# A change to a kernel

A Trainium2 kernel in Tile for eight cores. Each change is traced through the code before it is run; then its result is given, and at the end why.

## The inputs

From the reference program:

~~~python
kernel_name = 'mk_audio_tower_d1_tok_audfeat512_r4_b992f4'
~~~

The reference program's inputs, by name, type and shape, before any split over the cores:

~~~text
x: bfloat16 [16, 750, 128]
L0_tok_q_w: bfloat16 [128, 128]
L0_tok_q_b: bfloat16 [128]
L0_tok_k_w: bfloat16 [128, 128]
L0_tok_k_b: bfloat16 [128]
L0_tok_v_w: bfloat16 [128, 128]
L0_tok_v_b: bfloat16 [128]
L0_tok_o_w: bfloat16 [128, 128]
L0_tok_o_b: bfloat16 [128]
L0_tok_ln1_g: bfloat16 [128]
L0_tok_ln1_b: bfloat16 [128]
L0_tok_f1_w: bfloat16 [128, 512]
L0_tok_f1_b: bfloat16 [512]
L0_tok_f2_w: bfloat16 [512, 128]
L0_tok_f2_b: bfloat16 [128]
L0_tok_ln2_g: bfloat16 [128]
L0_tok_ln2_b: bfloat16 [128]
L0_tok_conv_w: bfloat16 [128, 128, 3]
L0_tok_conv_b: bfloat16 [128]
L0_attn_attention_weights: bfloat16 [128, 128]
L0_ffn_Wr: bfloat16 [128, 8]
L0_ffn_br: bfloat16 [8]
L0_ffn_W1: bfloat16 [8, 128, 512]
L0_ffn_b1: bfloat16 [8, 512]
L0_ffn_W2: bfloat16 [8, 512, 128]
L0_ffn_b2: bfloat16 [8, 128]
~~~

## The kernel

This version passes the check below.

~~~python
import concourse.tile as tile
import concourse.bass as bass
from concourse import mybir
A = mybir.AluOpType
F = mybir.ActivationFunctionType
X = mybir.AxisListType
f32 = mybir.dt.float32
bf = mybir.dt.bfloat16
f16 = mybir.dt.float16
i32 = mybir.dt.int32
NB, L, D, H, KT = 2, 750, 128, 8, 150
C6, PT = 6, 125
NROW = H * KT
NT, RT = 10, 120
NE, HID = 8, 512
NSTEP, NARY = 6, 17
EPS = 1e-5
def input_shard_spec():
    return {"x": (("core_a", "core_b", "hbm"), None, None)}
def kernel(tc, ins, outs):
    nc = tc.nc
    out = outs[0]
    V, S, G, T = nc.vector, nc.scalar, nc.gpsimd, nc.tensor
    with tc.sbuf_pool(name="sb", bufs=1) as sp, tc.psum_pool(name="ps", bufs=1) as pp:
        def sb(shape, dt, name, tag=None, bufs=1):
            return sp.tile(shape, dt, name=name, tag=tag or name, bufs=bufs)
        turn = [0, 0]
        def big(b, dt=f32, w=None):
            if w is None:
                w = turn[b]
                turn[b] ^= 1
            return pp.tile([128, 1024 if dt != bf else 2048], dt, name=f"p{b}", tag=f"p{b}{w}", bufs=1)
        S.preload_act_table(F.Exp)
        ones = sb([128, 128], bf, "ones"); V.memset(ones[:], 1.0)
        wrm = sb([128, 512], bf, "wrm"); V.memset(wrm[:], 0.0)
        onesf = sb([128, 128], f32, "onesf"); V.memset(onesf[:], 1.0)
        wps = big(0)
        for _ in range(9):
            T.matmul(wps[:, :512], ones[:], wrm[:], start=True, stop=True)
        xt = []
        for b in range(NB):
            xt.append(sb([PT, C6, D], bf, f"xt{b}"))
        cols = sb([128, 12], bf, "cols")
        def col(eng, i, n):
            eng.dma_start(out=cols[:, i:i + 1], in_=ins["L0_tok_" + n].rearrange("(p o) -> p o", o=1))
        wq = sb([D, D], bf, "wq"); wk = sb([D, D], bf, "wk"); wv = sb([D, D], bf, "wv"); wo = sb([D, D], bf, "wo")
        browp = sb([128, 3, D], bf, "browp")
        brp = sb([128, NE], bf, "brp")
        eb1 = sb([128, HID], bf, "eb1")
        eb2 = sb([128, D], bf, "eb2")
        f1w = sb([D, 512], bf, "f1w"); f2w = sb([D, 4, D], bf, "f2w"); cwr = sb([D, D, 3], bf, "cwr")
        wa = sb([D, D], bf, "wa"); wr = sb([D, NE], bf, "wr")
        w1 = sb([D, NE, HID], bf, "w1"); w2 = sb([D, NE, 4, D], bf, "w2")
        sy = nc.sync
        sy.dma_start(out=xt[0][:], in_=ins["x"][0, :, :].rearrange("(p c) d -> p c d", c=C6))
        sy.dma_start(out=wq[:], in_=ins["L0_tok_q_w"][:, :])
        col(sy, 0, "q_b")
        sy.dma_start(out=xt[1][:], in_=ins["x"][1, :, :].rearrange("(p c) d -> p c d", c=C6))
        sy.dma_start(out=wk[:], in_=ins["L0_tok_k_w"][:, :])
        sy.dma_start(out=wv[:], in_=ins["L0_tok_v_w"][:, :])
        col(sy, 1, "k_b")
        col(sy, 2, "v_b")
        ident = sb([128, 128], bf, "ident")
        G.affine_select(out=ident[:], in_=ones[:], pattern=[[-1, 128]], compare_op=A.is_equal, fill=0.0, base=0, channel_multiplier=1)
        BOf = sb([128, 128], f32, "BOf"); BO = sb([128, 128], bf, "BO")
        G.affine_select(out=BOf[:], in_=onesf[:], pattern=[[-16, 8], [0, 16]], compare_op=A.is_ge, fill=0.0, base=0, channel_multiplier=1)
        G.affine_select(out=BOf[:], in_=BOf[:], pattern=[[16, 8], [0, 16]], compare_op=A.is_ge, fill=0.0, base=15, channel_multiplier=-1)
        V.tensor_copy(BO[:], BOf[:])
        gsum = sb([128, 8], f32, "gsum"); jc = sb([128, 2], f32, "jc")
        G.affine_select(out=gsum[:], in_=onesf[:, :8], pattern=[[-16, 8]], compare_op=A.is_ge, fill=0.0, base=0, channel_multiplier=1)
        G.iota(jc[:, 0:1], pattern=[[0, 1]], base=17, channel_multiplier=1, allow_small_or_imprecise_dtypes=True)
        V.reduce_sum(jc[:, 1:2], gsum[:], X.X)
        jcol = sb([128, 1], f32, "jcol")
        V.scalar_tensor_tensor(jcol[:], jc[:, 1:2], -16.0, jc[:, 0:1], A.mult, A.add)
        c0 = 1.00001 / KT
        wk_c = sb([128, NB, NSTEP], f32, "wk_c"); dk_c = sb([128, NB, NSTEP], f32, "dk_c"); t0_c = sb([128, NB], f32, "t0_c")
        for b, sg in ((0, 1.0), (1, -1.0)):
            for s in range(NSTEP):
                V.memset(wk_c[:, b, s:s + 1], sg * c0 * NARY ** -(s + 1))
                dd = (NARY ** -(s + 2) - NARY ** -(s + 1)) if s < NSTEP - 1 else -(NARY ** -(s + 1))
                V.tensor_scalar(dk_c[:, b, s:s + 1], jcol[:], sg * c0 * dd, None, A.mult)
            V.tensor_scalar(t0_c[:, b:b + 1], jcol[:], sg * c0 / NARY, None, A.mult)
        qb, kb, vb, ob, g1, b1, g2, b2 = [cols[:, i:i + 1] for i in range(8)]
        def halves(ps, n=375):
            return ps[:].rearrange("p (a b) -> p a b", b=512)[:, :, :n]
        st = [dict() for _ in range(NB)]
        for b in range(NB):
            d = st[b]
            tp = big(b, bf)
            for c in range(C6):
                T.transpose(tp[:, c * 128:c * 128 + PT], xt[b][:, c, :], ident[:PT, :PT])
            xT = sb([D, C6, PT], bf, f"xT{b}"); xs = sb([D, 1], f32, f"xs{b}")
            S.activation(xT[:], tp[:, :768].rearrange("p (c t) -> p c t", t=128)[:, :, :PT], F.Copy, accum_out=xs[:])
            xTf = xT[:].rearrange("p c t -> p (c t)")
            d.update(xT=xT, xTf=xTf)
            ps = big(b)
            for h in range(2):
                T.matmul(ps[:, h * 512:h * 512 + 375], wq[:], xTf[:, h * 375:(h + 1) * 375], start=True, stop=True)
            q2 = sb([D, L], f32, f"q2{b}", f"sq{b}")
            S.activation(q2[:].rearrange("p (a b) -> p a b", a=2), halves(ps), F.Square, bias=qb)
            rep = big(b)
            for h in range(2):
                T.matmul(rep[:, h * 512:h * 512 + 375], BOf[:], q2[:, h * 375:(h + 1) * 375], start=True, stop=True)
            qr = sb([D, L], f32, f"qr{b}"); qs = sb([D, 1], f32, f"qs{b}")
            S.activation(qr[:].rearrange("p (a b) -> p a b", a=2), halves(rep), F.Copy, accum_out=qs[:])
            wst = sb([128, NSTEP], f32, f"wst{b}"); dst = sb([128, NSTEP], f32, f"dst{b}")
            tt = sb([128, 1], f32, f"tt{b}")
            V.tensor_scalar(tt[:], t0_c[:, b:b + 1], qs[:], None, A.mult)
            V.tensor_scalar(wst[:], wk_c[:, b, :], qs[:], None, A.mult)
            V.tensor_scalar(dst[:], dk_c[:, b, :], qs[:], None, A.mult)
            d.update(qr=qr, wst=wst, dst=dst, tt=tt, xs=xs)
        pSb = [big(b, w=1) for b in range(NB)]
        for s in range(NSTEP):
            for b in range(NB):
                d = st[b]
                cnt = sb([128, 1], f32, f"cnt{b}"); ind = sb([128, 1], bf, f"ind{b}"); tpre = sb([128, 1], f32, f"tpre{b}")
                junk = sb([128, L], bf, f"junk{b}", f"junk{b}")
                if b == 0:
                    V.tensor_scalar(junk[:], d["qr"][:], d["tt"][:], 0.0, A.is_ge, A.add, accum_out=cnt[:])
                    thr = KT - 0.5
                else:
                    S.activation(junk[:], d["qr"][:], F.Sign, bias=d["tt"][:], accum_out=cnt[:])
                    thr = 2 * KT - L - 0.5
                V.tensor_tensor(tpre[:], d["tt"][:], d["dst"][:, s:s + 1], A.add)
                V.tensor_scalar(ind[:], cnt[:], thr, None, A.is_ge)
                pS = pSb[b]
                T.matmul(pS[:, s:s + 1], BO[:], ind[:], start=True, stop=True)
                tn = sb([128, 1], f32, f"tt{b}_{s}")
                V.scalar_tensor_tensor(tn[:], pS[:, s:s + 1], d["wst"][:, s:s + 1], tpre[:], A.mult, A.add)
                d["tt"] = tn
        for t_ in (browp, brp, eb1, eb2):
            G.memset(t_[:], 0.0)
        sy.dma_start(out=wo[:], in_=ins["L0_tok_o_w"][:, :])
        for i, n in enumerate(["o_b", "f2_b", "conv_b"]):
            sy.dma_start(out=browp[0:1, i, :], in_=ins["L0_tok_" + n][None, :])
        for i, n in ((3, "o_b"), (4, "ln1_g"), (5, "ln1_b"), (6, "ln2_g"), (7, "ln2_b")):
            col(sy, i, n)
        sy.dma_start(out=f1w[:], in_=ins["L0_tok_f1_w"][:, :])
        sy.dma_start(out=cols[:, 8:12], in_=ins["L0_tok_f1_b"].rearrange("(k p) -> p k", k=4))
        sy.dma_start(out=f2w[:], in_=ins["L0_tok_f2_w"].rearrange("(k p) d -> p k d", k=4))
        sy.dma_start(out=cwr[:], in_=ins["L0_tok_conv_w"][:, :, :])
        sy.dma_start(out=wa[:], in_=ins["L0_attn_attention_weights"][:, :])
        sy.dma_start(out=wr[:], in_=ins["L0_ffn_Wr"][:, :])
        sy.dma_start(out=brp[0:1, :], in_=ins["L0_ffn_br"][None, :])
        sy.dma_start(out=eb1[0:NE, :], in_=ins["L0_ffn_b1"][:, :])
        sy.dma_start(out=eb2[0:NE, :], in_=ins["L0_ffn_b2"][:, :])
        sy.dma_start(out=w1[:], in_=ins["L0_ffn_W1"].rearrange("e d h -> d e h"))
        sy.dma_start(out=w2[:], in_=ins["L0_ffn_W2"].rearrange("e (k p) o -> p e k o", k=4))
        sel = sb([128, 8], bf, "sel")
        G.affine_select(out=sel[:], in_=ones[:, :8], pattern=[[-16, 8]], compare_op=A.is_equal, fill=0.0, base=0, channel_multiplier=1)
        qmask = sb([128, 8], bf, "qmask"); V.tensor_copy(qmask[:], BOf[:].rearrange("p (g j) -> p g j", j=16)[:, :, 0])
        tri = sb([128, 128], bf, "tri")
        G.affine_select(out=tri[:], in_=ones[:], pattern=[[1, 128]], compare_op=A.is_ge, fill=0.0, base=0, channel_multiplier=-1)
        iotaS = sb([PT, KT, 8], bf, "iotaS")
        G.iota(iotaS[:], pattern=[[1, KT], [0, 8]], base=1, channel_multiplier=0, allow_small_or_imprecise_dtypes=True)
        m8a = sb([RT, 15, 8], f32, "m8a"); m8 = sb([RT, 8], f32, "m8")
        G.affine_select(out=m8a[:], in_=onesf[:RT, :120].rearrange("p (a h) -> p a h", h=8), pattern=[[-8, 15], [-1, 8]], compare_op=A.is_equal, fill=0.0, base=0, channel_multiplier=1)
        V.reduce_sum(m8[:], m8a[:].rearrange("p a h -> p h a"), X.X)
        ra = sb([RT, 15], f32, "ra"); rp = sb([RT, 1], f32, "rp"); rowid = sb([RT, NT], f32, "rowid")
        G.affine_select(out=ra[:], in_=onesf[:RT, :15], pattern=[[-8, 15]], compare_op=A.is_ge, fill=0.0, base=0, channel_multiplier=1)
        V.reduce_sum(rp[:], ra[:], X.X)
        G.iota(rowid[:], pattern=[[15, NT]], base=0, channel_multiplier=0, allow_small_or_imprecise_dtypes=True)
        V.tensor_scalar(rowid[:], rowid[:], rp[:], None, A.add)
        Cm = sb([128, 128], bf, "Cm")
        V.tensor_scalar(Cm[:], ident[:], 1.0 / 128, None, A.subtract)
        mhalf = sb([PT, C6], f32, "mhalf"); V.memset(mhalf[:], -0.5)
        ecode = sb([PT, NE], f32, "ecode")
        G.iota(ecode[:], pattern=[[-1, NE]], base=NE, channel_multiplier=0, allow_small_or_imprecise_dtypes=True)
        iotaD = sb([PT, NE, PT], f16, "iotaD")
        G.iota(iotaD[:], pattern=[[128, NE], [1, PT]], base=0, channel_multiplier=0, allow_small_or_imprecise_dtypes=True)
        iotaN = sb([PT, 128], f16, "iotaN")
        G.iota(iotaN[:], pattern=[[-1, 128]], base=NE, channel_multiplier=0, allow_small_or_imprecise_dtypes=True)
        pcol = sb([PT, 1], f32, "pcol")
        G.iota(pcol[:], pattern=[[0, 1]], base=128 * NE, channel_multiplier=1, allow_small_or_imprecise_dtypes=True)
        for b in range(NB):
            d = st[b]
            xT, xTf = d["xT"], d["xTf"]
            ps = big(b, w=0)
            for h in range(2):
                T.matmul(ps[:, h * 512:h * 512 + 375], wk[:], xTf[:, h * 375:(h + 1) * 375], start=True, stop=True)
            kT = sb([D, L], bf, f"kT{b}")
            S.activation(kT[:].rearrange("p (a b) -> p a b", a=2), halves(ps), F.Identity, bias=kb)
            xm = sb([D, 1], bf, f"xm{b}")
            V.tensor_scalar(xm[:], d["xs"][:], 1.0 / L, None, A.mult)
            ups = big(b, w=0)
            T.matmul(ups[:, 0:1], wv[:], xm[:], start=True, stop=True)
            ucol = sb([D, 1], f32, f"ucol{b}")
            V.tensor_tensor(ucol[:], ups[:, 0:1], vb, A.add)
            nxm = sb([D, 1], bf, f"nxm{b}")
            V.tensor_scalar(nxm[:], d["xs"][:], -1.0 / L, None, A.mult)
            qp = big(b, w=0)
            for c in range(C6):
                T.matmul(qp[:PT, c * 128:(c + 1) * 128], xT[:, c, :], wq[:], start=True, stop=True)
            qt = sb([PT, C6, D], bf, f"qt{b}")
            S.activation(qt[:].rearrange("p c d -> p (c d)"), qp[:PT, :768], F.Copy)
            vp = big(b, w=0)
            for c in range(C6):
                T.matmul(vp[:PT, c * 128:(c + 1) * 128], xT[:, c, :], wv[:], start=True, stop=False)
                T.matmul(vp[:PT, c * 128:(c + 1) * 128], nxm[:, 0:1].to_broadcast([D, PT]), wv[:], start=False, stop=True)
            va = sb([PT, C6, 132], bf, f"va{b}")
            V.memset(va[:, :, 128:129], 1.0)
            S.activation(va[:, :, 0:128], vp[:PT, :768].rearrange("p (c d) -> p c d", d=128), F.Copy)
            d.update(kT=kT, ucol=ucol, qt=qt, va=va)
        colf = sb([128, 12], f32, "colf"); V.tensor_copy(colf[:, 3:], cols[:, 3:])
        g1, g2 = colf[:, 4:5], colf[:, 6:7]
        ob2 = sb([128, 1], f32, "ob2"); V.tensor_tensor(ob2[:], ob, b2, A.add)
        woC = sb([D, D], bf, "woC"); f2C = sb([D, 4, D], bf, "f2C"); mws = sb([D, 5], f32, "mws")
        V.reduce_sum(mws[:, 0:1], wo[:], X.X)
        V.reduce_sum(mws[:, 1:5], f2w[:], X.X)
        V.tensor_scalar(mws[:], mws[:], 1.0 / D, None, A.mult)
        V.tensor_scalar(woC[:], wo[:], mws[:, 0:1], None, A.subtract)
        for k in range(4):
            V.tensor_scalar(f2C[:, k, :], f2w[:, k, :], mws[:, 1 + k:2 + k], None, A.subtract)
        mb = sb([128, 2], f32, "mb")
        V.reduce_sum(mb[:], browp[:, 0:2, :], X.X)
        V.tensor_scalar(mb[:], mb[:], 1.0 / D, None, A.mult)
        for k in range(2):
            V.tensor_scalar(browp[:, k, :], browp[:, k, :], mb[:, k:k + 1], None, A.subtract)
        cw = sb([D, 3, D], bf, "cw")
        cp = big(0, bf)
        for k in range(3):
            T.transpose(cp[:, k * 128:(k + 1) * 128], cwr[:, :, k], ident[:])
        V.tensor_copy(cw[:], cp[:, :384].rearrange("p (k d) -> p k d", k=3))
        def stage_c(b):
            d = st[b]
            mrow = sb([128, L], bf, f"mrow{b}", f"junk{b}")
            if b == 0:
                V.tensor_scalar(mrow[:], d["qr"][:], d["tt"][:], None, A.is_ge)
            else:
                V.tensor_scalar(mrow[:], d["qr"][:], d["tt"][:], 0.0, A.add, A.is_ge)
            mp = big(b)
            for c in range(C6):
                T.matmul(mp[:PT, c * 8:(c + 1) * 8], mrow[:, c * PT:(c + 1) * PT], sel[:], start=True, stop=True)
            mT = sb([PT, C6, 8], bf, f"mT{b}")
            V.tensor_copy(mT[:].rearrange("p c h -> p (c h)"), mp[:PT, :48])
            cum = big(b)
            mTf = mT[:].rearrange("p c h -> p (c h)")
            T.matmul(cum[:PT, 0:48], tri[:PT, :PT], mTf, start=True, stop=False)
            for dl in range(1, C6):
                T.matmul(cum[:PT, dl * 8:48], ones[:PT, :PT], mTf[:, 0:48 - dl * 8], start=False, stop=dl == C6 - 1)
            sv = sb([PT, C6, 8], bf, f"sv{b}")
            V.tensor_tensor(sv[:].rearrange("p c h -> p (c h)"), cum[:PT, 0:48], mTf, A.mult)
            Gm = sb([PT, C6, KT, 8], bf, f"Gm{b}", f"ex{b}")
            for c in range(0, C6, 2):
                V.tensor_tensor(Gm[:, c:c + 2], iotaS[:, None, :, :].to_broadcast([PT, 2, KT, 8]),
                                sv[:, c:c + 2, None, :].to_broadcast([PT, 2, KT, 8]), A.is_equal)
            g0, g1_ = big(b), big(b)
            for c in range(C6):
                for j in range(3):
                    dstp = g0[:, j * 512:j * 512 + 400] if j < 2 else g1_[:, 0:400]
                    T.matmul(dstp, d["qt"][:, c, :], Gm[:, c].rearrange("p s h -> p (s h)")[:, j * 400:(j + 1) * 400],
                             start=c == 0, stop=c == C6 - 1)
            Qb = sb([D, KT, 8], bf, f"Qb{b}")
            for j in range(3):
                srcp = g0[:, j * 512:j * 512 + 400] if j < 2 else g1_[:, 0:400]
                V.scalar_tensor_tensor(Qb[:, j * 50:(j + 1) * 50, :], srcp.rearrange("p (s h) -> p s h", h=8), qb,
                                       qmask[:, None, :].to_broadcast([128, 50, 8]), A.add, A.mult)
            d.update(sv=sv, Qb=Qb[:].rearrange("p s h -> p (s h)"))
            sB = big(b)
            svr = sb([PT, C6, 15, 8], bf, f"svr{b}")
            G.tensor_copy(svr[:], sv[:, :, None, :].to_broadcast([PT, C6, 15, 8]))
            for c in range(C6):
                o = (c // 3) * 512 + (c % 3) * PT
                T.matmul(sB[:RT, o:o + PT], svr[:, c].rearrange("p a h -> p (a h)"), ident[:PT, :PT], start=True, stop=True)
            sBs = sb([RT, L], bf, f"sBs{b}")
            S.activation(sBs[:].rearrange("p (a b) -> p a b", a=2), halves(sB)[:RT], F.Copy)
            d.update(sBs=sBs)
        def stage_d(b):
            d = st[b]
            kT, Qb = d["kT"], d["Qb"]
            nmx = sb([RT, NT], bf, f"nmx{b}")
            for t in range(NT):
                ps = big(b)
                for h in range(2):
                    T.matmul(ps[:RT, h * 512:h * 512 + 375], Qb[:, t * RT:(t + 1) * RT], kT[:, h * 375:(h + 1) * 375], start=True, stop=True)
                V.reduce_max(nmx[:, t:t + 1], halves(ps)[:RT], X.XY, negate=True)
            ex = sb([PT, C6 * NROW], bf, f"ex{b}")
            nblk = C6 * NT
            for g in range(0, nblk, 8):
                ps = big(b)
                nb_ = min(8, nblk - g)
                for bk in range(0, nb_, 4):
                    blks = list(range(g + bk, g + bk + 4))
                    first = True
                    i = 0
                    while i < 4:
                        c, t0 = divmod(blks[i], NT)
                        n = min(4 - i, NT - t0)
                        T.matmul(ps[:PT, bk * 128 + i * RT:bk * 128 + (i + n) * RT], kT[:, c * PT:(c + 1) * PT],
                                 Qb[:, t0 * RT:(t0 + n) * RT], start=first, stop=False)
                        first = False
                        i += n
                    for i, blk in enumerate(blks):
                        t = blk % NT
                        T.matmul(ps[:PT, bk * 128 + i * RT:bk * 128 + (i + 1) * RT], nmx[:, t:t + 1].to_broadcast([RT, PT]),
                                 ident[:RT, :RT], start=False, stop=i == 3)
                S.activation(ex[:, g * RT:(g + nb_) * RT].rearrange("p (a b) -> p a b", b=480),
                             halves(ps, 480)[:PT, :nb_ // 4], F.Exp, scale=0.25)
            d.update(ex=ex)
            Sm = sb([RT, NT, L], bf, f"Sm{b}", f"Sm{b}")
            for t in range(NT):
                V.tensor_scalar(Sm[:, t, :], d["sBs"][:], rowid[:, t:t + 1], None, A.is_equal)
            asel = sb([RT, NT, D], bf, f"asel{b}")
            for t0 in range(0, NT, 5):
                ps = big(b)
                off = [(i // 3) * 512 + (i % 3) * 130 for i in range(5)]
                for i in range(5):
                    t = t0 + i
                    for c in range(C6):
                        T.matmul(ps[:RT, off[i]:off[i] + 129], ex[:, c * NROW + t * RT:c * NROW + (t + 1) * RT],
                                 d["va"][:, c, 0:129], start=c == 0, stop=c == C6 - 1)
                for i0, n in ((0, 3), (3, 2)):
                    vw = ps[:RT, off[i0]:off[i0] + 130 * n].rearrange("p (t k) -> p t k", k=130)
                    ri = sb([RT, 3], f32, f"ri{b}"); rm = sb([RT, 3, 8], f32, f"rm{b}")
                    V.reciprocal(ri[:, :n], vw[:, :, 128])
                    V.tensor_tensor(rm[:, :n, :], ri[:, :n, None].to_broadcast([RT, n, 8]), m8[:, None, :].to_broadcast([RT, n, 8]), A.mult)
                    V.tensor_tensor(asel[:, t0 + i0:t0 + i0 + n, :].rearrange("p t (h e) -> p t h e", e=16),
                                    vw[:, :, 0:128].rearrange("p t (h e) -> p t h e", e=16),
                                    rm[:, :n, :, None].to_broadcast([RT, n, 8, 16]), A.mult)
            ps = big(b)
            for h in range(2):
                for t in range(NT):
                    T.matmul(ps[:, h * 512:h * 512 + 375], asel[:, t, :], Sm[:, t, h * 375:(h + 1) * 375], start=t == 0, stop=t == NT - 1)
            aT = sb([D, L], bf, f"aT{b}")
            S.activation(aT[:].rearrange("p (a b) -> p a b", a=2), halves(ps), F.Identity, bias=d["ucol"][:])
            d.update(aT=aT)
        def rstd_of(ps, b, nm):
            sq = sb([PT, C6, D], f32, f"sq{b}", f"sq{b}"); ss = sb([PT, C6], f32, f"ss{b}"); rs = sb([PT, C6], f32, f"rs{nm}{b}")
            S.activation(sq[:].rearrange("p c d -> p (c d)"), ps[:PT, :768], F.Square)
            V.reduce_sum(ss[:], sq[:], X.X)
            V.tensor_scalar(ss[:], ss[:], 1.0 / D, EPS, A.mult, A.add)
            G.tensor_tensor(rs[:], ss[:], mhalf[:], A.pow)
            return rs
        def v6(ps):
            return ps[:PT, :768].rearrange("p (c d) -> p c d", d=D)
        def stage_f(b):
            d = st[b]
            aT, xT = d["aT"], d["xT"]
            ps = big(b)
            for c in range(C6):
                o = ps[:PT, c * 128:(c + 1) * 128]
                T.matmul(o, aT[:, c * PT:(c + 1) * PT], woC[:], start=True, stop=False)
                T.matmul(o, xT[:, c, :], Cm[:], start=False, stop=False)
                T.matmul(o, ones[:, :PT], browp[:, 0, :], start=False, stop=True)
            rs = rstd_of(ps, b, "a")
            hn = sb([PT, C6, D], bf, f"hn{b}", f"h2{b}")
            V.tensor_tensor(hn[:], v6(ps), rs[:, :, None].to_broadcast([PT, C6, D]), A.mult)
            tp = big(b, bf)
            for c in range(C6):
                T.transpose(tp[:, c * 128:c * 128 + PT], hn[:, c, :], ident[:PT, :PT])
            h1T = sb([D, C6, PT], bf, f"h1T{b}")
            S.activation(h1T[:], tp[:, :768].rearrange("p (c t) -> p c t", t=128)[:, :, :PT], F.Identity, bias=b1, scale=g1)
            h1f = h1T[:].rearrange("p c t -> p (c t)")
            ao = big(b)
            for h in range(2):
                T.matmul(ao[:, h * 512:h * 512 + 375], wo[:], aT[:, h * 375:(h + 1) * 375], start=True, stop=True)
            aoT = sb([D, L], f32, f"aoT{b}", f"qr{b}")
            S.activation(aoT[:].rearrange("p (a b) -> p a b", a=2), halves(ao), F.Identity, bias=ob2[:])
            ff = sb([D, 4, L], bf, f"ff{b}", f"Sm{b}")
            for k in range(4):
                fp = big(b)
                for h in range(2):
                    T.matmul(fp[:, h * 512:h * 512 + 375], f1w[:, k * 128:(k + 1) * 128], h1f[:, h * 375:(h + 1) * 375], start=True, stop=True)
                o = ff[:, k, :].rearrange("p (a b) -> p a b", a=2)
                if k != 1:
                    S.activation(o, halves(fp), F.Relu, bias=colf[:, 8 + k:9 + k])
                else:
                    V.tensor_scalar(o, halves(fp), colf[:, 8 + k:9 + k], 0.0, A.add, A.max)
            ps = big(b)
            for c in range(C6):
                o = ps[:PT, c * 128:(c + 1) * 128]
                T.matmul(o, h1T[:, c, :], Cm[:], start=True, stop=False)
                for k in range(4):
                    T.matmul(o, ff[:, k, c * PT:(c + 1) * PT], f2C[:, k, :], start=False, stop=False)
                T.matmul(o, ones[:, :PT], browp[:, 1, :], start=False, stop=True)
            rs = rstd_of(ps, b, "b")
            h2 = sb([PT, C6, D], bf, f"h2{b}")
            V.tensor_tensor(h2[:], v6(ps), rs[:, :, None].to_broadcast([PT, C6, D]), A.mult)
            tp = big(b, bf)
            for c in range(C6):
                T.transpose(tp[:, c * 128:c * 128 + PT], h2[:, c, :], ident[:PT, :PT])
            fT = sb([D, 8, PT], bf, f"fT{b}")
            V.scalar_tensor_tensor(fT[:, 1:7, :], tp[:, :768].rearrange("p (c t) -> p c t", t=128)[:, :, :PT], g2,
                                   aoT[:].rearrange("p (c t) -> p c t", t=PT), A.mult, A.add)
            V.memset(fT[:, 0, 0:1], 0.0)
            V.memset(fT[:, 7, PT - 1:PT], 0.0)
            V.tensor_copy(fT[:, 0, 1:PT], fT[:, 6, 0:PT - 1])
            V.tensor_copy(fT[:, 7, 0:PT - 1], fT[:, 1, 1:PT])
            ps = big(b)
            for c in range(C6):
                o = ps[:PT, c * 128:(c + 1) * 128]
                for k in range(3):
                    T.matmul(o, fT[:, c + k, :], cw[:, k, :], start=k == 0, stop=False)
                T.matmul(o, ones[:, :PT], browp[:, 2, :], start=False, stop=True)
            r0 = sb([PT, 3, D], f32, f"r0{b}", f"sq{b}"); h = sb([PT, 3, D], f32, f"h{b}")
            pv = v6(ps).rearrange("p (j e) d -> p j e d", e=2)
            S.activation(r0[:], pv[:, :, 0, :], F.Relu)
            V.tensor_tensor(h[:], pv[:, :, 1, :], r0[:], A.max)
            d.update(h=h)
        def plain_ln(h, b, nm, dst_):
            stt = sb([PT, 3, 6], f32, f"bst{b}"); mv = sb([PT, 3, 2], f32, f"mv{b}"); rs = sb([PT, 3], f32, f"lrs{nm}{b}")
            for c in range(3):
                V.bn_stats(stt[:, c, :], h[:, c, :])
            for c in range(3):
                V.bn_aggr(mv[:, c, :], stt[:, c, :])
            V.tensor_scalar(rs[:], mv[:, :, 1], EPS, None, A.add)
            G.tensor_tensor(rs[:], rs[:], mhalf[:, :3], A.pow)
            for c in range(3):
                V.tensor_scalar(dst_[:, c, :], h[:, c, :], mv[:, c, 0:1], rs[:, c:c + 1], A.subtract, A.mult)
        def stage_g(b):
            d = st[b]
            h = d["h"]
            n = sb([PT, 3, D], bf, f"n{b}")
            plain_ln(h, b, "a", n)
            tp = big(b, bf)
            for c in range(3):
                T.transpose(tp[:, c * 128:c * 128 + PT], n[:, c, :], ident[:PT, :PT])
            nT = sb([D, 3, PT], bf, f"nT{b}")
            V.tensor_copy(nT[:], tp[:, :384].rearrange("p (c t) -> p c t", t=128)[:, :, :PT])
            nTf = nT[:].rearrange("p c t -> p (c t)")
            pj = big(b)
            T.matmul(pj[:, :375], wa[:], nTf, start=True, stop=True)
            pjT = sb([D, 375], bf, f"pjT{b}")
            V.tensor_copy(pjT[:], pj[:, :375])
            th = sb([PT, 3, 375], f32, f"th{b}", f"ex{b}")
            s0, s1 = big(b), big(b)
            for c in range(3):
                o = s0[:PT, c * 512:c * 512 + 375] if c < 2 else s1[:PT, :375]
                T.matmul(o, pjT[:, c * PT:(c + 1) * PT], nTf, start=True, stop=True)
            S.activation(th[:, 0:2, :], halves(s0)[:PT], F.Tanh)
            S.activation(th[:, 2, :], s1[:PT, :375], F.Tanh)
            nm = sb([PT, 3], f32, f"nm{b}"); rsum = sb([PT, 3], f32, f"rsum{b}")
            V.reduce_max(nm[:], th[:], X.X, negate=True)
            P = sb([PT, 3, 375], bf, f"P{b}", f"h1T{b}")
            for c in range(3):
                S.activation(P[:, c, :], th[:, c, :], F.Exp, bias=nm[:, c:c + 1], accum_out=rsum[:, c:c + 1])
            V.reciprocal(rsum[:], rsum[:])
            pt = big(b, bf)
            for tcn in range(3):
                for sc in range(3):
                    T.transpose(pt[:PT, tcn * 512 + sc * 128:tcn * 512 + sc * 128 + PT], P[:, sc, tcn * PT:(tcn + 1) * PT], ident[:PT, :PT])
            PTt = sb([PT, 3, 3, PT], bf, f"PTt{b}", f"asel{b}")
            for tcn in range(3):
                V.tensor_copy(PTt[:, tcn], pt[:PT, tcn * 512:tcn * 512 + 384].rearrange("p (s t) -> p s t", t=128)[:, :, :PT])
            av = big(b)
            for sc in range(3):
                for tcn in range(3):
                    T.matmul(av[:PT, sc * 128:(sc + 1) * 128], PTt[:, tcn, sc, :], n[:, tcn, :], start=tcn == 0, stop=tcn == 2)
            hh = sb([PT, 3, D], f32, f"hh{b}")
            for sc in range(3):
                V.scalar_tensor_tensor(hh[:, sc, :], av[:PT, sc * 128:(sc + 1) * 128], rsum[:, sc:sc + 1], h[:, sc, :], A.mult, A.add)
            n2 = sb([PT, 3, D], bf, f"n2{b}")
            plain_ln(hh, b, "b", n2)
            d.update(hh=hh, n2=n2)
        def stage_m(b):
            d = st[b]
            n2 = d["n2"]
            tp = big(b, bf)
            for c in range(3):
                T.transpose(tp[:, c * 128:c * 128 + PT], n2[:, c, :], ident[:PT, :PT])
            n2T = sb([D, 3, PT], bf, f"n2T{b}")
            S.activation(n2T[:], tp[:, :384].rearrange("p (c t) -> p c t", t=128)[:, :, :PT], F.Copy)
            lgp = big(b)
            for c in range(3):
                T.matmul(lgp[:PT, c * 8:(c + 1) * 8], n2T[:, c, :], wr[:], start=True, stop=False)
                T.matmul(lgp[:PT, c * 8:(c + 1) * 8], ones[:, :PT], brp[:], start=False, stop=True)
            lv = lgp[:PT, :24].rearrange("p (c e) -> p c e", e=NE)
            lg = sb([PT, 3, NE], f32, f"lg{b}"); mx = sb([PT, 3], f32, f"mx{b}"); mx2 = sb([PT, 3], f32, f"mx2{b}")
            V.reduce_max(mx[:], lv, X.X)
            V.tensor_tensor(lg[:], lv, mx[:, :, None].to_broadcast([PT, 3, NE]), A.is_equal)
            V.tensor_tensor(lg[:], lg[:], ecode[:, None, :].to_broadcast([PT, 3, NE]), A.mult)
            V.reduce_max(mx2[:], lg[:], X.X)
            cd = sb([PT, 3], f32, f"cd{b}")
            V.tensor_scalar(cd[:], mx2[:], -128.0, pcol[:, 0:1], A.mult, A.add)
            Dg = sb([PT, 3, NE * PT], bf, f"Dg{b}", f"Sm{b}")
            ohp = sb([PT, 3, 128], bf, f"ohp{b}")
            for c in range(3):
                V.tensor_scalar(Dg[:, c, :], iotaD[:].rearrange("p e t -> p (e t)"), cd[:, c:c + 1], None, A.is_equal)
            for c in range(3):
                V.tensor_scalar(ohp[:, c, :], iotaN[:], mx2[:, c:c + 1], None, A.is_equal)
            xm = sb([D, NE, 3, PT], bf, f"xm{b}", f"ex{b}")
            for c in range(3):
                ps = big(b)
                for j in range(2):
                    T.matmul(ps[:, j * 512:j * 512 + 500], n2[:, c, :], Dg[:, c, j * 500:(j + 1) * 500], start=True, stop=True)
                for j in range(2):
                    o = xm[:, 4 * j:4 * j + 4, c, :]
                    i_ = ps[:, j * 512:j * 512 + 500].rearrange("p (e t) -> p e t", t=PT)
                    if j == 0:
                        S.activation(o, i_, F.Copy)
                    else:
                        V.tensor_copy(o, i_)
            op = big(b, bf)
            for c in range(3):
                T.transpose(op[:, c * 128:c * 128 + PT], ohp[:, c, :], ident[:PT, :PT])
            ohT = sb([128, 3, PT], bf, f"ohT{b}")
            S.activation(ohT[:], op[:, :384].rearrange("p (c t) -> p c t", t=128)[:, :, :PT], F.Copy)
            ohf = ohT[:].rearrange("p c t -> p (c t)")
            hT = sb([D, 4, 375], bf, f"hT{b}", f"fT{b}")
            for k0 in (0, 2):
                ps = big(b)
                for k in (k0, k0 + 1):
                    o = ps[:, (k % 2) * 512:(k % 2) * 512 + 375]
                    for e in range(NE):
                        T.matmul(o, w1[:, e, k * 128:(k + 1) * 128], xm[:, e].rearrange("p c t -> p (c t)"), start=e == 0, stop=False)
                    T.matmul(o, eb1[:, k * 128:(k + 1) * 128], ohf, start=False, stop=True)
                    if k % 2 == 0:
                        S.activation(hT[:, k, :], o, F.Relu)
                    else:
                        V.tensor_scalar(hT[:, k, :], o, 0.0, None, A.max)
            Y = sb([PT, 3, NE, D], bf, f"Y{b}", f"ex{b}")
            for c in range(3):
                ps = big(b)
                for j in range(2):
                    for k in range(4):
                        T.matmul(ps[:PT, j * 512:(j + 1) * 512], hT[:, k, c * PT:(c + 1) * PT], w2[:, 4 * j:4 * j + 4, k, :], start=k == 0, stop=k == 3)
                    o = Y[:, c, 4 * j:4 * j + 4, :].rearrange("p e o -> p (e o)")
                    if j == 0:
                        S.activation(o, ps[:PT, 0:512], F.Copy)
                    else:
                        V.tensor_copy(o, ps[:PT, 512:1024])
            ps = big(b)
            for c in range(3):
                o = ps[:PT, c * 128:(c + 1) * 128]
                for e in range(NE):
                    T.matmul(o, Dg[:, c, e * PT:(e + 1) * PT], Y[:, c, e, :], start=e == 0, stop=False)
                T.matmul(o, ohT[:, c, :], eb2[:], start=False, stop=True)
            ot = sb([PT, 3, D], bf, f"ot{b}")
            V.tensor_tensor(ot[:], ps[:PT, :384].rearrange("p (c d) -> p c d", d=D), d["hh"][:], A.add)
            d.update(ot=ot)
        for b in range(NB):
            stage_c(b)
        ov = out.rearrange("(r b) (p c) d -> b p r (c d)", b=NB, c=3)
        every = [sb([PT, 8, 3 * D], bf, f"every{b}") for b in range(NB)]
        with tc.collective(replica_groups=[list(range(8))], shared_outs=[e[:] for e in every], sems=2) as cc:
            for b in range(NB):
                stage_d(b)
                stage_f(b)
                stage_g(b)
                stage_m(b)
                cc.remote_dma_broadcast_einops(every[b][:], st[b]["ot"][:].rearrange("p c d -> p (c d)"), remote_sem=cc.sems[b], repeat="R p f -> S p R f")
            for b in range(NB):
                cc.wait_inc(cc.sems[b], 16, acquire=[every[b][:]])
                nc.sync.dma_start(out=ov[b], in_=every[b][:])
~~~

## The check

Each version is built for the chip and then run in the instruction-level simulator with its race detector on. The run must end, and the outputs must be finite and agree with the reference within bounds. A version can fail by a data race, a semaphore race, a deadlock, NaN or inf, wrong values, a read of memory that it has not written, or a refusal by the build. The simulator fills memory that was never written with NaN and refuses most reads of bytes that still belong to an earlier tile. Tile gives a tile its slot at its first write; tiles of one tag take their slots in the order in which the code first writes them, while other ready work may be reordered; a deadlock over slots is found when the kernel is built.

## Change 1, to the kernel above

~~~diff
--- before.py
+++ after.py
@@ -15,6 +15,8 @@
 NE, HID = 8, 512
 NSTEP, NARY = 6, 17
 EPS = 1e-5
+RLO, RHI = 1e-30, 1e30
+EG = mybir.EngineType
 def input_shard_spec():
     return {"x": (("core_a", "core_b", "hbm"), None, None)}
 def kernel(tc, ins, outs):
@@ -265,15 +267,16 @@
             sBs = sb([RT, L], bf, f"sBs{b}")
             S.activation(sBs[:].rearrange("p (a b) -> p a b", a=2), halves(sB)[:RT], F.Copy)
             d.update(sBs=sBs)
-        def stage_d(b):
+        def stage_d(b, exact):
             d = st[b]
             kT, Qb = d["kT"], d["Qb"]
-            nmx = sb([RT, NT], bf, f"nmx{b}")
-            for t in range(NT):
-                ps = big(b)
-                for h in range(2):
-                    T.matmul(ps[:RT, h * 512:h * 512 + 375], Qb[:, t * RT:(t + 1) * RT], kT[:, h * 375:(h + 1) * 375], start=True, stop=True)
-                V.reduce_max(nmx[:, t:t + 1], halves(ps)[:RT], X.XY, negate=True)
+            if exact:
+                nmx = sb([RT, NT], bf, f"nmx{b}")
+                for t in range(NT):
+                    ps = big(b)
+                    for h in range(2):
+                        T.matmul(ps[:RT, h * 512:h * 512 + 375], Qb[:, t * RT:(t + 1) * RT], kT[:, h * 375:(h + 1) * 375], start=True, stop=True)
+                    V.reduce_max(nmx[:, t:t + 1], halves(ps)[:RT], X.XY, negate=True)
             ex = sb([PT, C6 * NROW], bf, f"ex{b}")
             nblk = C6 * NT
             for g in range(0, nblk, 8):
@@ -287,10 +290,10 @@
                         c, t0 = divmod(blks[i], NT)
                         n = min(4 - i, NT - t0)
                         T.matmul(ps[:PT, bk * 128 + i * RT:bk * 128 + (i + n) * RT], kT[:, c * PT:(c + 1) * PT],
-                                 Qb[:, t0 * RT:(t0 + n) * RT], start=first, stop=False)
+                                 Qb[:, t0 * RT:(t0 + n) * RT], start=first, stop=not exact and i + n == 4)
                         first = False
                         i += n
-                    for i, blk in enumerate(blks):
+                    for i, blk in enumerate(blks if exact else ()):
                         t = blk % NT
                         T.matmul(ps[:PT, bk * 128 + i * RT:bk * 128 + (i + 1) * RT], nmx[:, t:t + 1].to_broadcast([RT, PT]),
                                  ident[:RT, :RT], start=False, stop=i == 3)
@@ -299,8 +302,9 @@
             d.update(ex=ex)
             Sm = sb([RT, NT, L], bf, f"Sm{b}", f"Sm{b}")
             for t in range(NT):
-                V.tensor_scalar(Sm[:, t, :], d["sBs"][:], rowid[:, t:t + 1], None, A.is_equal)
+                (G if t in (2, 5, 8) and not exact else V).tensor_scalar(Sm[:, t, :], d["sBs"][:], rowid[:, t:t + 1], None, A.is_equal)
             asel = sb([RT, NT, D], bf, f"asel{b}")
+            ri = sb([RT, NT], f32, f"ri{b}")
             for t0 in range(0, NT, 5):
                 ps = big(b)
                 off = [(i // 3) * 512 + (i % 3) * 130 for i in range(5)]
@@ -311,9 +315,10 @@
                                  d["va"][:, c, 0:129], start=c == 0, stop=c == C6 - 1)
                 for i0, n in ((0, 3), (3, 2)):
                     vw = ps[:RT, off[i0]:off[i0] + 130 * n].rearrange("p (t k) -> p t k", k=130)
-                    ri = sb([RT, 3], f32, f"ri{b}"); rm = sb([RT, 3, 8], f32, f"rm{b}")
-                    V.reciprocal(ri[:, :n], vw[:, :, 128])
-                    V.tensor_tensor(rm[:, :n, :], ri[:, :n, None].to_broadcast([RT, n, 8]), m8[:, None, :].to_broadcast([RT, n, 8]), A.mult)
+                    tt0 = t0 + i0
+                    rm = sb([RT, 3, 8], f32, f"rm{b}")
+                    V.reciprocal(ri[:, tt0:tt0 + n], vw[:, :, 128])
+                    V.tensor_tensor(rm[:, :n, :], ri[:, tt0:tt0 + n, None].to_broadcast([RT, n, 8]), m8[:, None, :].to_broadcast([RT, n, 8]), A.mult)
                     V.tensor_tensor(asel[:, t0 + i0:t0 + i0 + n, :].rearrange("p t (h e) -> p t h e", e=16),
                                     vw[:, :, 0:128].rearrange("p t (h e) -> p t h e", e=16),
                                     rm[:, :n, :, None].to_broadcast([RT, n, 8, 16]), A.mult)
@@ -321,9 +326,9 @@
             for h in range(2):
                 for t in range(NT):
                     T.matmul(ps[:, h * 512:h * 512 + 375], asel[:, t, :], Sm[:, t, h * 375:(h + 1) * 375], start=t == 0, stop=t == NT - 1)
-            aT = sb([D, L], bf, f"aT{b}")
+            aT = d["aT"] if exact else sb([D, L], bf, f"aT{b}")
             S.activation(aT[:].rearrange("p (a b) -> p a b", a=2), halves(ps), F.Identity, bias=d["ucol"][:])
-            d.update(aT=aT)
+            d.update(aT=aT, ri=ri)
         def rstd_of(ps, b, nm):
             sq = sb([PT, C6, D], f32, f"sq{b}", f"sq{b}"); ss = sb([PT, C6], f32, f"ss{b}"); rs = sb([PT, C6], f32, f"rs{nm}{b}")
             S.activation(sq[:].rearrange("p c d -> p (c d)"), ps[:PT, :768], F.Square)
@@ -392,7 +397,7 @@
                 for k in range(3):
                     T.matmul(o, fT[:, c + k, :], cw[:, k, :], start=k == 0, stop=False)
                 T.matmul(o, ones[:, :PT], browp[:, 2, :], start=False, stop=True)
-            r0 = sb([PT, 3, D], f32, f"r0{b}", f"sq{b}"); h = sb([PT, 3, D], f32, f"h{b}")
+            r0 = sb([PT, 3, D], f32, f"r0{b}", f"sq{b}"); h = d["h"] if "h" in d else sb([PT, 3, D], f32, f"h{b}")
             pv = v6(ps).rearrange("p (j e) d -> p j e d", e=2)
             S.activation(r0[:], pv[:, :, 0, :], F.Relu)
             V.tensor_tensor(h[:], pv[:, :, 1, :], r0[:], A.max)
@@ -533,11 +538,32 @@
         ov = out.rearrange("(r b) (p c) d -> b p r (c d)", b=NB, c=3)
         every = [sb([PT, 8, 3 * D], bf, f"every{b}") for b in range(NB)]
         with tc.collective(replica_groups=[list(range(8))], shared_outs=[e[:] for e in every], sems=2) as cc:
+            stage_d(0, False)
+            stage_f(0)
+            stage_d(1, False)
+            okc = sb([RT, 2, NT], f32, "okc"); okn = sb([128, 1], bf, "okn"); okf = sb([1, 1], i32, "okf")
+            V.memset(okn[:], 0.0)
             for b in range(NB):
-                stage_d(b)
-                stage_f(b)
-                stage_g(b)
-                stage_m(b)
+                V.tensor_scalar(okc[:, b, :], st[b]["ri"][:], RLO, None, A.is_ge)
+                V.scalar_tensor_tensor(okc[:, b, :], st[b]["ri"][:], RHI, okc[:, b, :], A.is_le, A.mult)
+            okr = sb([RT, 1], f32, "okr")
+            V.reduce_sum(okr[:], okc[:], X.XY)
+            V.tensor_copy(okn[:RT, :], okr[:])
+            okp = big(0)
+            T.matmul(okp[:, 0:1], ones[:], okn[:], start=True, stop=True)
+            V.tensor_scalar(okf[:], okp[0:1, 0:1], float(2 * NROW), None, A.is_lt)
+            bad = nc.values_load(okf[0:1, 0:1], engines=[EG.PE, EG.Activation, EG.DVE, EG.Pool], min_val=0, max_val=1,
+                                 skip_runtime_bounds_check_because="a comparison gives 0 or 1")
+            with tc.If(bad > 0):
+                stage_d(0, True)
+                stage_f(0)
+                stage_d(1, True)
+            stage_g(0)
+            stage_f(1)
+            stage_m(0)
+            stage_g(1)
+            stage_m(1)
+            for b in range(NB):
                 cc.remote_dma_broadcast_einops(every[b][:], st[b]["ot"][:].rearrange("p c d -> p (c d)"), remote_sem=cc.sems[b], repeat="R p f -> S p R f")
             for b in range(NB):
                 cc.wait_inc(cc.sems[b], 16, acquire=[every[b][:]])
~~~

### Trace

1. The hunks, in order.
 - Constants: adds `RLO, RHI` and `EG`.
 - `stage_d` head: gains `exact`; `nmx` and its ten score passes now run only when it is true.
 - Score loop: the `stop` flag changes and the shift matmuls with `nmx` are skipped. PSUM tags `p{b}0/1`.
 - `Sm`: rows t = 2, 5, 8 go to `G` on the fast path.
 - `ri`: becomes one `[RT, NT]` tile, indexed by `tt0`.
 - `aT`: reused when `exact`; `ri` is stored in `st[b]`.
 - `stage_f`: `h` is reused if already in `d`.
 - Main body: new stage order, the check chain `okc/okr/okn/okp/okf`, a register load, an `If`, and both broadcasts moved to the end.

2. Score loop on the fast path. For g=0, bk=0 the blocks are 0..3: t0=0, n=4, `start=True`, and `stop=not exact and i + n == 4` is true. For g=8, bk=0 the blocks are 8..11: the first piece has c=0, t0=8, n=2, columns 0:240, start True, stop False. The second has c=1, t0=0, n=2, columns 240:480, start False, stop True. For g=56, nb_=4, the blocks are 56..59: c=5, t0=6, n=4. Question: does the second piece add to stale data? The Trainium skill's PSUM page states that `first_mm` clears the bits of the whole 2 KiB bank over the written quadrants, and a later matmul overwrites where the bit is clear. Both pieces write 125 partitions, so the same four quadrants. bk=4 starts at column 512, the next bank, with its own start. The last matmul in each bank carries stop=True. Each piece is a full K=128 product needing no further addend, so the scores are complete.

3. Without the shift, `F.Exp, scale=0.25` sees raw scores. Softmax is unchanged by a row shift, because `va` column 128 is 1.0 and `V.reciprocal` divides by the same sum. Question: overflow? `ex` is bf16, with fp32's exponent range, so scaled scores up to about 88 are finite; the guard passes sums from 1e-30 to 1e30, so up to about 69. A score is a 16-element dot product per head times 0.25. The input distribution is not printed, so its size cannot be computed; projected activations of ordinary scale stay far below that. This remains a modest risk, and it ends in the `If` path or an inf.

4. `Sm` on Pool. `G.tensor_scalar(Sm[:, t, :], d["sBs"][:], rowid[:, t:t + 1], None, A.is_equal)`: all operands are in SBUF, start at partition 0, with a one-column scalar per partition. Pool's ban concerns PSUM, and none is involved. Each Pool core reads and writes its own partitions, so nothing crosses cores. `sBs` comes from ACT and `rowid` from DVE, in tracked tiles, and the matmuls reading `Sm` wait on both writers. The Trainium skill does not list `is_equal` for this instruction on Pool; the small doubt stays.

5. `ri`. Trips: t0=0 gives tt0=0, n=3 and tt0=3, n=2; t0=5 gives tt0=5, n=3 and tt0=8, n=2. Columns 0..9 are all written before `okc` reads `st[b]["ri"][:]`. The `rm` line reads just the columns written. No unwritten byte.

6. The check chain. `okc[:, b, :]` is [120,10]; first `ri >= 1e-30`, then `(ri <= 1e30) * okc`. Both b slices are filled before `reduce_sum(okr, okc, XY)`, at most 20 per row. `okn` is zeroed on 128 rows, then rows 0:120 get okr; 20 is exact in bf16. The ones matmul sums to 120*20 = 2400, and `float(2 * NROW)` is 2*8*150 = 2400. `is_lt` gives 0 when every row is good. Question: could the constant count rows that never exist? 2*10*120 = 2400 equals it exactly. `okp[0:1, 0:1]` is written by that matmul, DVE may read PSUM, and `okf` is int32 in SBUF. DVE's two SBUF inputs in the `okc` line both start at partition 0, so the differing-quadrant hang does not apply.

7. The register and the `If`. `values_load` names PE, Activation, DVE and Pool. The body uses T, S, V and, through `rstd_of`, `G.tensor_tensor`; no DMA is in `stage_d` or `stage_f`. So every engine with body work has the value. SP has neither body work nor the value.

8. Slots across the `If`, with bufs=1. Question: does the body ask for a slot held by a tile needed afterwards? For b=0 it takes nmx0, ex0, Sm0 (Sm then ff), asel0, ri0, rm0, sq0, ss0, rsa0, rsb0, h20, h1T0, qr0 (aoT) and fT0. The earlier holders' last readers are in `stage_d(0, False)`, `stage_f(0)` or the `okc` lines, all before the `If`. For b=1 it takes nmx1, ex1, Sm1, asel1, ri1 and rm1; the earlier holders ended in `stage_d(1, False)` or the `okc` lines. Values needed afterwards are `h` of b=0 and `aT` of b=1. Both were first written outside, and the body rewrites the same handle (`d["h"] if "h" in d`, `d["aT"] if exact`). No later tile is written only in the branch, so a branch not taken leaves valid data.

9. Inputs of the recomputation: kT, Qb, sBs, va, ucol and xT have their own tags and no successor tile. The `qr` tile gave its slot to `aoT`, but its last reader is `stage_c`. `ff` displaced `Sm`, yet the exact path rebuilds `Sm` whole (all ten t, on V). Closed.

10. Stage order. After the `If`: g0, f1, m0, g1, m1. All work tags carry b, so the two batches share no slot, and per b the order d, f, g, m holds. PSUM tags `p0*` and `p1*` are separate: four tags of 4 KiB, the 16 KiB per partition. `okp = big(0)` takes the alternating slot of b=0; its last reader is `okf`. The parity flip is harmless: pairs such as s0, s1 still get alternate tags.

11. Semaphores. Both broadcasts now follow both `stage_m` calls; b=0 uses `cc.sems[0]`, b=1 uses `cc.sems[1]`, and each wait is still for 16 on its own semaphore. The bytes sent, `ot0` and `ot1`, are different tiles. Nothing is shared between the two.

12. Space: growth is a few hundred bytes per partition (okc 80 bytes, small columns, wider `ri`). The largest per-batch tiles, about 14.4 KB and 15 KB twice, leave the rough total near 190 KiB of about 208. No issue.

13. Weighing. No certain fault appears. The riskiest new access is the read of `h` and `aT` after the conditional rewrite; `h = d["h"] if "h" in d else sb(...)` and `aT = d["aT"] if exact else sb(...)` close it. Remaining doubts: unshifted exponent range, Pool's `is_equal` form, and how the builder handles a branch inside the collective. The forecast is that the version passes.

Verdict before the run: it passes the check (chance of passing: 79 in 100).

### Result

The version passed the check.

## Why change 1 passed

A near version read memory that it had not written, or went out of bounds:

~~~text
concourse.bass_interp.WorkerFailure: Worker process crashed during simulation: 1 (exit code 1), 2 (exit code 1), 3 (exit code 1), 4 (exit code 1), 5 (exit code 1), 6 (exit code 1), 7 (exit code 1), 8 (exit code 1)
Worker 1 raised RuntimeError: Attempt to read data for sbuf tensor h0_1502 (id: 221) accessed memory that's potentially conflicting with
- h0_935 (line 28, id: 184)
(The other workers' errors are in this exception's `raised`, and on stderr.)
~~~

From that version to this one:

~~~diff
--- before.py
+++ after.py
@@ -327,5 +327,5 @@
                 for t in range(NT):
                     T.matmul(ps[:, h * 512:h * 512 + 375], asel[:, t, :], Sm[:, t, h * 375:(h + 1) * 375], start=t == 0, stop=t == NT - 1)
-            aT = sb([D, L], bf, f"aT{b}")
+            aT = d["aT"] if exact else sb([D, L], bf, f"aT{b}")
             S.activation(aT[:].rearrange("p (a b) -> p a b", a=2), halves(ps), F.Identity, bias=d["ucol"][:])
             d.update(aT=aT, ri=ri)
@@ -398,5 +398,5 @@
                     T.matmul(o, fT[:, c + k, :], cw[:, k, :], start=k == 0, stop=False)
                 T.matmul(o, ones[:, :PT], browp[:, 2, :], start=False, stop=True)
-            r0 = sb([PT, 3, D], f32, f"r0{b}", f"sq{b}"); h = sb([PT, 3, D], f32, f"h{b}")
+            r0 = sb([PT, 3, D], f32, f"r0{b}", f"sq{b}"); h = d["h"] if "h" in d else sb([PT, 3, D], f32, f"h{b}")
             pv = v6(ps).rearrange("p (j e) d -> p j e d", e=2)
             S.activation(r0[:], pv[:, :, 0, :], F.Relu)
~~~

The place most likely to break was a tile that the `If` body rewrites and later code reads: `h` of batch 0, read by `stage_g(0)`, and `aT` of batch 1, read by `stage_f(1)`. `stage_f(0)` is traced twice, once before and once inside `with tc.If(bad > 0):`. In the passing version the second trace takes `h = d["h"] if "h" in d else sb(...)`, so it writes the tile already made, and `stage_g(0)` reads one tile whether or not the body runs.

The near version called `sb(...)` again. The second tile, tag `h0`, bufs=1, got its slot by a first write that stands inside the body. With the body skipped, `stage_g(0)` read the second tile while the bytes still belonged to the first. The message says so: a read of `h0_1502` conflicts with `h0_935`. Which of the printed reads of `h` came first is not in the message; that the body was skipped is likely, since a run body would have written the new tile.

The `aT` line has the same shape. The message names only `h0`; an `aT` failure alone is not run.

The rule, that most reads of bytes that still belong to an earlier tile are refused, comes from the stated check and the message.

On a chip. No chip run of this version is shown, and a pass in the simulator leaves that open.

The trace in hindsight. The forecast was right, and step 8 decided it: it names both rewritten handles and both conditional lines, the lines the near version lacked.

One loose step. Step 3 says "the guard passes sums from 1e-30 to 1e30, so up to about 69". The guard tests `ri`, the reciprocal of a sum over all 750 keys, so 69 holds as an upper bound on a scaled score; where many scores are equal, the guard already fails from about 62.

The result settles the simulator's and build's acceptance of `is_equal` on Pool and of the branch inside the collective. On the exponent range it shows that the outputs are right for these inputs, by the fast path or by the `If`. The taken branch likely did not run. Step 12 rested on a rough total.

To carry over. When a stage is traced a second time inside a conditional block with no `Else`, check each tile that it writes and later code reads: the conditional trace must write the tile first written outside, not a new tile of the same tag.
